# A change to a kernel

A Trainium2 kernel in raw Bass. Each change is traced through the code before it is run; then its result is given, and at the end why.

## The inputs

The reference program's inputs, by name, type and shape:

~~~text
L0_attn_a_x: float32 [4, 1024, 128]
L0_attn_a_Wk: float32 [128, 128]
L0_attn_a_Wq: float32 [128, 128]
L0_attn_a_Wv: float32 [128, 128]
L0_attn_a_Wo: float32 [128, 128]
L0_attn_a_bo: float32 [128]
L0_attn_a_kln_w: float32 [8]
L0_attn_a_kln_b: float32 [8]
L0_attn_a_qln_w: float32 [8]
L0_attn_a_qln_b: float32 [8]
L0_attn_b_ternary_factor_u: float32 [1024, 128]
L0_attn_b_ternary_factor_v: float32 [1024, 128]
L0_ffn_ln1_g: float32 [128]
L0_ffn_ln1_b: float32 [128]
L0_ffn_attn_w: float32 [128, 128]
L0_ffn_ln2_g: float32 [128]
L0_ffn_ln2_b: float32 [128]
L0_ffn_gate_w: float32 [8, 128]
L0_ffn_gate_proj: float32 [8, 512, 128]
L0_ffn_up_proj: float32 [8, 512, 128]
L0_ffn_down_proj: float32 [8, 128, 512]
~~~

## The kernel

This version passes the check below. Parts that the changes do not touch are left out, as marked.

~~~python
from contextlib import ExitStack
import concourse.bass as bass
from concourse import mybir
F32 = mybir.dt.float32
F32R = mybir.dt.float32r
BF16 = mybir.dt.bfloat16
U32 = mybir.dt.uint32
I32 = mybir.dt.int32
ALU = mybir.AluOpType
ACT = mybir.ActivationFunctionType
AX = mybir.AxisListType
P = 128
BATCH, SEQ, DIM = 4, 1024, 128
TILES = SEQ // P
ALL = BATCH * TILES
HALF = 512
# ... lines 17 to 24 left out
EXPERTS, INTER = 8, 512
# ... lines 26 to 28 left out
TOP = 2
UNROLL = 8
HALVES = 2
FULL_NB = TOP * ALL // HALVES - (EXPERTS - 1)
HALF_NB = TOP * ALL // HALVES + EXPERTS - 1
NB = TOP * ALL + EXPERTS - 1
RING = 4
ROW = DIM + 2
DUMP = TOP * ALL * P
CLEARED = range(0, NB, RING)
def scattered_by(blocks, i):
    return 16 * len(range(i, blocks, RING))
# ... lines 41 to 49 left out
def row_moments(dve, link, stats, mean, spread, work, tiles, spread_twice=None):
    even, odd = stats[:, 0:tiles, 1], stats[:, 0:tiles, 4]
    link(dve.tensor_tensor(mean, even, odd, ALU.add))
    link(dve.tensor_tensor(work, even, odd, ALU.subtract))
    link(dve.scalar_tensor_tensor(out=work, in0=work, scalar=0.25, in1=work, op0=ALU.mult, op1=ALU.mult))
    link(dve.tensor_tensor(spread, stats[:, 0:tiles, 2], stats[:, 0:tiles, 5], ALU.add))
    link(dve.scalar_tensor_tensor(out=spread, in0=spread, scalar=1.0 / DIM, in1=work, op0=ALU.mult, op1=ALU.add))
    link(dve.tensor_scalar(mean, mean, 0.5, None, ALU.mult))
    if spread_twice is not None:
        link(dve.tensor_scalar(spread_twice, spread, 1.0 + EPS, EPS * EPS, ALU.mult, ALU.add))
    return dve.tensor_scalar(spread, spread, EPS, None, ALU.add)
MOMENT_LINKS = 6
def half_columns(a):
    n = ALL // HALVES
    return slice(a * n, (a + 1) * n), slice(2 * a * n, (2 * a + 1) * n), slice((2 * a + 1) * n, (2 * a + 2) * n)
def half_moments(dve, link, k, a):
    mine, plain, twice = half_columns(a)
    return row_moments(dve, link, k["stats"][:, mine, :], k["x_mean"][:, mine], k["x_dev"][:, plain], k["x_work"][:, :],
                       ALL // HALVES, k["x_dev"][:, twice])
def half_deviations(act, k, a):
    _, plain, twice = half_columns(a)
    both = k["x_dev"][:, plain.start:twice.stop]
    return act.activation(both, both, ACT.Sqrt)
def half_scales(dve, link, k, a):
    mine, plain, twice = half_columns(a)
    both = slice(plain.start, twice.stop)
    link(dve.reciprocal(k["x_rstd"][:, both], k["x_dev"][:, both]))
    return dve.scalar_tensor_tensor(out=k["x_away"][:, mine], in0=k["x_mean"][:, mine], scalar=-1.0, in1=k["x_rstd"][:, twice],
                                    op0=ALU.mult, op1=ALU.mult)
def start_free(eng, *sems):
    for s in sems:
        eng.sem_inc(s, 1)
def clear_semaphores(nc, sems):
    with nc.Block() as block:
        @block.gpsimd
        def _(pool):
            numbers = sorted(s.num for s in sems)
            while numbers:
                n = 1
                while n < len(numbers) and numbers[n] == numbers[0] + n:
                    n += 1
                pool.sem_clear(range(numbers[0], numbers[0] + n))
                del numbers[:n]
def setup_phase(nc, d, k):
    with ExitStack() as ctx, ExitStack() as phase:
        def sb(name, shape, dt=F32):
            return ctx.enter_context(nc.sbuf_tensor(name, shape, dt))
        sems = []
        def sem(name):
            sems.append(ctx.enter_context(nc.semaphore(name)))
            return sems[-1]
        small_raw = sb("small_raw", [P, 2, DIM])
        row_twice = sb("row_twice", [P, 1])
        vec_row = sb("vec_row", [1, 4 * HD + DIM])
        ones_row = sb("ones_row", [1, P])
        vec_rows = ctx.enter_context(nc.psum_tensor("vec_rows", [P, HALF], F32))
        small_turned = ctx.enter_context(nc.psum_tensor("small_turned", [P, HALF], F32))
        row_numbers = ctx.enter_context(nc.psum_tensor("row_numbers", [P, HALF], F32))
# ... lines 108 to 115 left out
        block = phase.enter_context(nc.Block())
        @block.sync
        def _(sp):
            sp.dma_start(k["x"][:, 0:TILES * DIM].rearrange("p (n e) -> p n e", e=DIM),
                         d["x"][0].rearrange("(n p) e -> p n e", p=P)).then_inc(x_in, 16)
            for i, name in enumerate(("qln_w", "qln_b", "kln_w", "kln_b")):
# ... lines 122 to 124 left out
            for i, name in enumerate(("Wq", "Wk", "Wv")):
# ... lines 126 to 129 left out
            for i, name in enumerate(("ln1_g", "ln1_b", "ln2_g", "ln2_b")):
# ... lines 131 to 134 left out
        @block.scalar
# ... lines 136 to 139 left out
        @block.gpsimd
# ... lines 141 to 158 left out
        @block.vector
# ... lines 160 to 185 left out
        @block.tensor
# ... lines 187 to 199 left out
        phase.close()
        clear_semaphores(nc, sems)
def attention_phase(nc, d, k):
# ... lines 203 to 210 left out
    with ExitStack() as ctx, ExitStack() as phase:
        def sb(name, shape, dt=F32):
            return ctx.enter_context(nc.sbuf_tensor(name, shape, dt))
        sems = []
        def sem(name):
            sems.append(ctx.enter_context(nc.semaphore(name)))
            return sems[-1]
        stats, mean, spread, work, dev, rstd = (sb(n, [P, TILES, 6] if n == "a_stats" else [P, TILES]) for n in
# ... lines 219 to 239 left out
        banks = [ctx.enter_context(nc.psum_tensor(f"a_bank{i}", [P, HALF], F32)) for i in range(RINGS)]
        o_acc = ctx.enter_context(nc.psum_tensor("a_o_acc", [P, SEQ], F32))
        x_in, rows_clear, link_sem, var_ready, dev_ready, z_ready, stack_ready, shift_ready = (
# ... lines 243 to 249 left out
        block = phase.enter_context(nc.Block())
# ... lines 251 to 264 left out
        def max_units():
            for qt in range(TILES):
                w = (qt + 1) * P
                for part, (k0, k1) in enumerate(((0, min(w, HALF)), (HALF, w)) if w > HALF else ((0, w),)):
# ... lines 269 to 273 left out
        LAST_OF = [max(i for i, s in enumerate(SCORES) if s[0] == j) for j in range(TILES)]
        DIAGONAL = {max(i for i, s in enumerate(SCORES) if s[0] == j and s[3] == j * P): j for j in range(TILES)}
        FIRST_HIGH = min(i for i, s in enumerate(SCORES) if s[3] == HALF)
# ... lines 277 to 284 left out
        def sequence(g, prev, prep, follows):
            first_stack = 4 if g == GROUPS - 1 else 0
            begin, end, made = PLACE[first_stack + 4], 36, 0
            for i in range(SCORE_UNITS):
# ... lines 289 to 291 left out
                for step in [s for s, at in enumerate(PLACE) if at == i]:
# ... lines 293 to 313 left out
                for step in [s for s, at in enumerate(PLACE) if at == i]:
# ... lines 315 to 320 left out
                    if prep and g == 1:
                        if step < 3:
                            yield ("token_stats", "token_dev", "token_norm")[step], 0
# ... lines 324 to 369 left out
        @block.sync
        def _(sp):
            for nb in range(1, BATCH):
                sp.dma_start(k["x"][:, nb * TILES * DIM:(nb + 1) * TILES * DIM].rearrange("p (n e) -> p n e", e=DIM),
                             d["x"][nb].rearrange("(n p) e -> p n e", p=P)).then_inc(x_in, 16)
            def clear_sent(name):
                for n in CLEARED:
                    m = min(RING, NB - n)
# ... lines 378 to 393 left out
            clear_sent("f1")
# ... lines 395 to 397 left out
            for b in range(BATCH - 1):
# ... lines 399 to 401 left out
            u = Units(BATCH - 1, UNITS_BEFORE)
# ... lines 403 to 405 left out
        @block.tensor
        def _(pe):
            def turn_tiles(u, src, tiles, *made):
                out = u.next()
                u.wait_empty(pe, *made)
                for i, t in enumerate(tiles):
# ... lines 412 to 418 left out
            def turn_z(u, nb, tiles):
                pe.wait_ge(z_ready, nb + 1)
                return turn_tiles(u, lambda t: z[:, t, :], tiles)
# ... lines 422 to 473 left out
            def project_out(u, n, turned):
                out = u.next()
                u.wait_empty(pe, turned)
                for i, t in enumerate(tiles_of(n)):
# ... lines 478 to 512 left out
            z_made = {tiles[0]: turn_z(u, 0, tiles) for tiles in OPENING_TILES}
# ... lines 514 to 524 left out
            for b in range(BATCH - 1):
# ... lines 526 to 532 left out
            b, u = BATCH - 1, Units(BATCH - 1, UNITS_BEFORE)
# ... lines 534 to 538 left out
            normed = [turn_out(u, GROUPS * BATCH - 1, n) for n in range(HALVES_OF)]
# ... lines 540 to 542 left out
        @block.scalar
        def _(act):
            def token_dev(nb):
                act.wait_ge(var_ready, 2 * nb + 1)
                act.activation(dev[:, :], spread[:, :], ACT.Sqrt).then_inc(dev_ready, 1)
            def first_head_dev():
                act.wait_ge(first_var, 1)
                act.activation(qk_dev[:, :, :, 0:GROUP], qk_var[:, :, :, 0:GROUP], ACT.Sqrt).then_inc(first_dev, 1)
            def head_dev(nb, heads=slice(0, HEADS)):
                act.wait_ge(var_ready, 2 * nb + 2)
                act.activation(qk_dev[:, :, :, heads], qk_var[:, :, :, heads], ACT.Sqrt).then_inc(dev_ready, 1)
            def empty_z(u, tiles):
                src = u.next()
                u.wait_full(act)
                act.copy(zT[:, tiles[0] * P:(tiles[-1] + 1) * P], src[:, 0:len(tiles) * P]).then_inc(u.free(), 1)
# ... lines 558 to 605 left out
            for tiles in OPENING_TILES:
                empty_z(u, tiles)
# ... lines 608 to 617 left out
            for b in range(BATCH - 1):
# ... lines 619 to 623 left out
            b, u = BATCH - 1, Units(BATCH - 1, UNITS_BEFORE)
            for g in (1, 2, 3):
                group(u, b, g, True, False, g < GROUPS - 1)
            empty_out(GROUPS * BATCH - 1)
# ... lines 628 to 632 left out
        @block.gpsimd
        def _(pool):
# ... lines 635 to 698 left out
            for b in range(BATCH - 1):
# ... lines 700 to 704 left out
            b, u = BATCH - 1, Units(BATCH - 1, UNITS_BEFORE)
            for g in (1, 2, 3):
                group(u, b, g, True, False, g < GROUPS - 1)
        @block.vector
        def _(dve):
            flat_stats = k["stats"][:, :, :].rearrange("p t s -> p (t s)")
            def x_tile(nb, t):
                return k["x"][:, ds((nb * TILES + t) * DIM, DIM)]
            def token_stats(link, nb):
                if not (isinstance(nb, int) and nb == 0):
                    dve.wait_ge(x_in, 16 * (BATCH - 1))
                for t in range(TILES):
                    ins = dve.bn_stats(stats[:, t, :], x_tile(nb, t))
                link(ins)
                row_moments(dve, link, stats, mean[:, :], spread[:, :], work[:, :], TILES).then_inc(var_ready, 1)
            def token_norm(link, nb):
                dve.wait_ge(dev_ready, 2 * nb + 1)
                link(dve.reciprocal(rstd[:, :], dev[:, :]))
                for t in range(TILES):
                    ins = dve.tensor_scalar(z[:, t, :], x_tile(nb, t), mean[:, t:t + 1], rstd[:, t:t + 1], ALU.subtract, ALU.mult)
                ins.then_inc(z_ready, 1)
            def square_sums(link, nb, heads=slice(0, HEADS)):
# ... lines 727 to 731 left out
                dve.tensor_scalar(var, var, 1.0 / HD, EPS, ALU.mult, ALU.add).then_inc(var_ready, 1)
            def head_rstd(nb, heads=slice(0, HEADS)):
                dve.wait_ge(dev_ready, 2 * nb + 2)
                dve.reciprocal(qk_rstd[:, :, :, heads], qk_dev[:, :, :, heads]).then_inc(rstd_ready, 1)
            def first_group(u, link):
# ... lines 737 to 750 left out
                link(dve.reciprocal(qk_rstd[:, :, :, heads], qk_dev[:, :, :, heads]))
# ... lines 752 to 787 left out
            def normalise(u, link, g, n):
# ... lines 789 to 792 left out
                link(dve.reciprocal(o_den[:, mine, :], o[:, :, :, HD]))
# ... lines 794 to 807 left out
            def out_stats(b, n):
                for t in range(2 * n, 2 * n + 2):
                    ins = dve.bn_stats(flat_stats[:, ds((b * TILES + t) * 6, 6)], x_tile(b, t))
                if b == BATCH // HALVES - 1 and n == TILES // 2 - 1:
# ... lines 812 to 816 left out
            def group(u, link, b, g, prev, prep, follows):
                ahead, projected = (g + 1) % GROUPS, []
                for what, n in sequence(g, prev, prep, follows):
# ... lines 820 to 837 left out
                    elif what == "token_stats":
                        token_stats(link, b + 1)
# ... lines 840 to 846 left out
            token_stats(link, 0)
# ... lines 848 to 864 left out
            for b in range(BATCH - 1):
# ... lines 866 to 870 left out
            b = BATCH - 1
# ... lines 872 to 882 left out
        phase.close()
        clear_semaphores(nc, sems)
def moe_phase(nc, d, k, name, first_time, out_dram=None):
    GROUPS_ALL = ALL // GTOK
    HALF_GROUPS = GROUPS_ALL // HALVES
# ... lines 888 to 892 left out
    HALF_TILES = ALL // HALVES
    FLAT = HALF_TILES * EXPERTS
    SENT = TOP * HALF_TILES
# ... lines 896 to 899 left out
    with ExitStack() as ctx, ExitStack() as phase:
        def sb(n, shape, dt=F32):
            return ctx.enter_context(nc.sbuf_tensor(f"{name}_{n}", shape, dt))
        sems = []
        def sem(n):
            sems.append(ctx.enter_context(nc.semaphore(f"{name}_{n}")))
            return sems[-1]
        def pair(n):
            return [ctx.enter_context(nc.psum_tensor(f"{name}_{n}{i}", [P, HALF], F32)) for i in range(2)]
        LAST = ALL - TILES
        mean2, work2, spread2, dev2, rstd2 = (sb(n, [P, HALF_TILES]) for n in ("mean2", "work2", "spread2", "dev2", "rstd2"))
        h = sb("h", [P, ALL * DIM])
        y_away = sb("y_away", [P, HALF_TILES])
        norm_all = sb("norm_all", [P, ALL, ROW])
        logits, pick, other, chosen = (sb(n, [P, ALL, EXPERTS]) for n in ("logits", "pick", "other", "chosen"))
        count0, count1, place = (sb(n, [P, HALF_TILES, EXPERTS]) for n in ("count0", "count1", "place"))
# ... lines 916 to 921 left out
        beyond, places_of = sb("beyond", [P, HALF_TILES, EXPERTS]), sb("places_of", [P, TOP, HALF_TILES, EXPERTS])
        at_block = sb("at_block", [P, NB, ZONES * EXPERTS])
        expert_sum, zone, code_of = sb("expert_sum", [P, NB]), sb("zone", [P, NB]), sb("code_of", [P, NB])
        expert_of = sb("expert_of", [1, NB], I32)
# ... lines 926 to 939 left out
        y_rows = [sb(f"y_rows{i}", [P, DIM]) for i in range(RING)]
        sent_rows, back_rows = k["sent_rows", name], k["back_rows"]
        landing = [h[:, :], norm_all[:, :, :].rearrange("p t e -> p (t e)")]
        norm, normT = inner, silu
        gate, up, out = pair("gate"), pair("up"), pair("out")
        inner_turn = out
        t_turn, y_ps = (ctx.enter_context(nc.psum_tensor(f"{name}_{n}", [P, HALF], F32)) for n in ("t_turn", "y_ps"))
        tally = [t_turn, y_ps]
        raw_in = [sem(f"raw_in{i}") for i in range(RAWS)]
        weight_full, weight_hi, weight_free, down_taken = (
            sem(n) for n in ("weight_full", "weight_hi", "weight_free", "down_taken"))
        link_sem, stats_done, var_ready, dev_ready, scale_ready = (
            sem(n) for n in ("link", "stats_done", "var_ready", "dev_ready", "scale_ready"))
        last_stats, y_part, late_y_done = (sem(n) for n in ("last_stats", "y_part", "late_y_done"))
        y_done, norm_ready, turn_full, normT_ready, product_full, product_free = (
            sem(n) for n in ("y_done", "norm_ready", "turn_full", "normT_ready", "product_full", "product_free"))
        norm_kept, gap_ready, ratio_ready = (sem(n) for n in ("norm_kept", "gap_ready", "ratio_ready"))
        chosen_ready, counts_full, places_ready, table_ready, x_summed = (
            sem(n) for n in ("chosen_ready", "counts_full", "places_ready", "table_ready", "x_summed"))
        sent, scattered = (k[n, name] for n in ("sent", "scattered"))
        sems.extend(sent)
        if not first_time:
            sems.extend(scattered)
        loaded = [sem(f"loaded{i}") for i in range(UNROLL)]
        t_turned, t32_ready, goes_ready, t_hi_ready, t_lo_ready, gate_full, up_full, inner_turned, y_full, y_ready = (
            sem(n) for n in ("t_turned", "t32_ready", "goes_ready", "t_hi_ready", "t_lo_ready", "gate_full", "up_full",
                             "inner_turned", "y_full", "y_ready"))
        silu_ready, inner_ready, innerT_ready = (
            [sem(f"{n}{i}") for i in range(2)] for n in ("silu_ready", "inner_ready", "innerT_ready"))
        landed = [sem(f"landed{g}") for g in range(GROUPS_ALL)]
        first_added, token_done = sem("first_added"), sem("token_done")
        out_stored = sem("out_stored")
        weights_kept, weights_in = sem("weights_kept"), sem("weights_in")
        prepared = [*w_hi, *w_lo, w_down]
        PIECES = 2
        PIECE = UNITS * P // PIECES
        KEPT = UNITS * P // HALF
        factors_in, factors_scaled, factors_turned, factors_kept = (
# ... lines 978 to 984 stand in the diff
            e, mat = divmod(c - DOWNS, 2)
            return e, mat, slice(e * INTER, (e + 1) * INTER)
        def beside(a, turn_no, g):
            if not (a and first_time):
                return range(0)
            at = DOWNS + 2 * (turn_no * HALF_GROUPS + g)
            return range(at, at + 2)
        def groups(a):
            return range(a * HALF_GROUPS, (a + 1) * HALF_GROUPS)
        def step_of(a, turn_no, g):
            return (2 * a + turn_no) * HALF_GROUPS + g - a * HALF_GROUPS
        def tiles(a):
            return slice(a * HALF_TILES, (a + 1) * HALF_TILES)
        @block.sync
        def _(sp):
            if not first_time:
                for i, w in enumerate(prepared):
# ... lines 1002 to 1004 left out
            for c in range(CHUNKS if first_time else 0):
# ... lines 1006 to 1020 left out
            def kept_by(n):
                return KEPT * len(prepared) * (n - UNROLL) // (NB - UNROLL)
            def bring_back(a):
                sp.wait_ge(x_summed, SUM_PARTS)
                for i, s in enumerate(scattered):
                    sp.wait_ge(s, scattered_by((HALF_NB, NB)[a], i))
                rows = back_rows[0:DUMP, :].rearrange("(t p n) e -> p t n e", p=P, n=TOP)
                for g in range(HALF_GROUPS):
                    at = a * HALF_TILES + g * GTOK
                    sp.dma_start(landing[a][:, g * TOP * COLS:(g + 1) * TOP * COLS].rearrange("p (t n e) -> p t n e", n=TOP, e=DIM),
                                 rows[:, at:at + GTOK, :, :]).then_inc(landed[a * HALF_GROUPS + g], 16)
            if first_time:
                sp.wait_ge(weight_full, CHUNKS)
                for rows, src in ((slice(0, RANK), "u"), (slice(RANK, P), "v")):
                    sp.dma_start(factors[rows], d[src].rearrange("(c r) z -> r c z", r=RANK)).then_inc(factors_in, 16)
            sp.wait_ge(sent[0], 16 * SENT)
            for n in range(UNROLL):
                load(n)
            if first_time:
                sp.wait_ge(weight_free, CHUNKS - DOWNS)
                sp.wait_ge(down_taken, DOWNS)
            for n in range(UNROLL, NB):
                if n == FULL_NB:
                    sp.wait_ge(sent[1], 16 * SENT)
                sp.wait_ge(goes_ready, n - UNROLL + 1)
                load(n)
                if first_time:
                    for piece in range(kept_by(n), kept_by(n + 1)):
                        keep_weights(piece)
                if n == BACK_AFTER:
# ... lines 1051 to 1056 stand in the diff
                sp.wait_ge(token_done, GTOK * (g + 1))
                sp.dma_start(rows[:, g * GTOK:(g + 1) * GTOK, :], x[:, g * GTOK:(g + 1) * GTOK, :]).then_inc(out_stored, 16)
            if out_dram is not None:
                for g in groups(0):
                    store(g)
            if out_dram is not None:
                bring_back(1)
                for g in groups(1):
                    store(g)
                sp.wait_ge(out_stored, 16 * GROUPS_ALL)
        @block.tensor
        def _(pe):
            def turn_weight(c):
                pe.wait_ge(raw_in[c % RAWS], 16 * (c // RAWS + 1))
                if c >= DOWNS + 2:
                    pe.wait_ge(weight_free, c - 1 - DOWNS)
                elif c >= 2:
# ... lines 1074 to 1077 left out
            def head(a, turn_no):
# ... lines 1079 to 1094 left out
                for i, g in enumerate(mine):
# ... lines 1096 to 1107 left out
            def count(a):
                pe.wait_ge(chosen_ready, a + 1)
                flat = chosen[:, tiles(a), :].rearrange("p t e -> p (t e)")
# ... lines 1111 to 1115 left out
            if first_time:
# ... lines 1117 to 1119 left out
            if first_time:
# ... lines 1121 to 1125 left out
            if first_time:
# ... lines 1127 to 1167 left out
            for b in range(NB):
# ... lines 1169 to 1173 left out
                if b + 1 < NB:
# ... lines 1175 to 1183 left out
                if b + 1 < NB:
                    experts[b + 1] = expert(b + 1)
            for b in (NB - 2, NB - 1):
                turn_inner(b)
                down(b - 1, experts.pop(b - 1))
            down(NB - 1, experts.pop(NB - 1))
        @block.scalar
        def _(act):
            def normalise(g):
                a = g // HALF_GROUPS
                twice = half_columns(a)[2].start - a * HALF_TILES
# ... lines 1195 to 1197 left out
                for t in range(GTOK):
                    at = g * GTOK + t
                    ins = act.activation(norm[g % 2][:, t * DIM:(t + 1) * DIM], k["x"][:, at * DIM:(at + 1) * DIM], ACT.Identity,
                                         bias=k["x_away"][:, at:at + 1], scale=k["x_rstd"][:, twice + at:twice + at + 1])
                ins.then_inc(norm_ready, 1)
            def plain_rows(g):
                plain = half_columns(1)[1].start - HALF_TILES
                for t in range(g * GTOK, (g + 1) * GTOK):
                    ins = act.activation(h[:, t * DIM:(t + 1) * DIM], k["x"][:, t * DIM:(t + 1) * DIM], ACT.Identity,
                                         bias=y_away[:, t - HALF_TILES:t - HALF_TILES + 1], scale=k["x_rstd"][:, plain + t:plain + t + 1])
# ... lines 1208 to 1215 left out
            def head(a, turn_no):
                if turn_no:
                    act.wait_ge(var_ready, 1 + 2 * a)
                    act.activation(dev2[:, :], spread2[:, :], ACT.Sqrt).then_inc(dev_ready, 1)
# ... lines 1220 to 1225 left out
                for i, g in enumerate(mine):
                    act.wait_ge(turn_full, step_of(a, turn_no, g) + 1)
                    act.activation(normT[g % 2][:, :], gate[g % 2][:, :], ACT.Identity, bias=k["ln_cols"][:, 2 * turn_no + 1:2 * turn_no + 2],
                                   scale=k["ln_cols"][:, 2 * turn_no:2 * turn_no + 1]).then_inc(normT_ready, 1)
# ... lines 1230 to 1233 left out
                    if turn_no and not a and i == 1:
                        act.wait_ge(var_ready, 2)
                        half_deviations(act, k, 1).then_inc(dev_ready, 1)
# ... lines 1237 to 1240 left out
            if first_time:
# ... lines 1242 to 1245 left out
            if first_time:
                act.wait_ge(factors_in, 32)
                act.activation(k["uv"][:, :], k["uv"][:, :], ACT.Identity, scale=MSG_SCALE).then_inc(factors_scaled, 1)
# ... lines 1249 to 1256 left out
                    act.wait_ge(up_full, b - 1)
                act.copy(t_hi[b % 2][:, :], t32[b % 2][:, :]).then_inc(t_hi_ready, 1)
            def copy_turned(b):
                p = b % 2
                act.wait_ge(inner_turned, b + 1)
                if b >= 2:
                    act.wait_ge(y_full, b - 1)
                act.copy(innerT[p][:, :], inner_turn[p][:, :]).then_inc(innerT_ready[p], 1)
            high_rows(0)
            for b in range(NB):
                p = b % 2
                if b + 1 < NB:
                    high_rows(b + 1)
                act.wait_ge(gate_full, b + 1)
                if b >= 2:
                    act.wait_ge(inner_ready[p], b // 2)
                act.activation(silu[p][:, :], gate[p][:, :], ACT.Silu).then_inc(silu_ready[p], 1)
# ... lines 1274 to 1279 stand in the diff
                return tiles_of_x[:, g * COLS:(g + 1) * COLS].rearrange("p (t e) -> p t e", e=DIM)
            def over_row(column):
                return column.unsqueeze(2).broadcast_to([P, GTOK, DIM])
            def centre(g):
                mine = slice(g * GTOK, (g + 1) * GTOK)
                pool.tensor_tensor(by_tile(h, g), by_tile(k["x"], g), over_row(k["x_mean"][:, mine]), ALU.subtract).then_inc(y_part, 1)
            centre(0)
            for g in range(HALF_GROUPS):
                if g + 1 < HALF_GROUPS:
                    centre(g + 1)
                plain = half_columns(0)[1].start + g * GTOK
                pool.wait_ge(y_part, g + 1)
                pool.tensor_tensor(by_tile(h, g), by_tile(h, g), over_row(k["x_rstd"][:, plain:plain + GTOK]), ALU.mult).then_inc(y_done, 1)
            def send(a, j):
                t, n = a * HALF_TILES + j // TOP, j % TOP
                pool.indirect_dma_start(sent_rows[:, :], bass.IndirectOffsetOnAxis(ap=row_of[:, n, t:t + 1], axis=0),
                                        norm_all[:, t, :], None).then_inc(sent[a], 16)
            def scatter(n):
                pool.wait_ge(y_ready, n + 1)
                pool.indirect_dma_start(back_rows[:, :], bass.IndirectOffsetOnAxis(ap=goes_to[n % UNROLL][:, :], axis=0),
                                        y_rows[n % RING][:, :], None).then_inc(scattered[n % RING], 16)
# ... lines 1301 to 1303 left out
            pool.wait_ge(places_ready, HALVES)
            for j in range(LEAD):
                send(1, j)
            for n in range(NB):
# ... lines 1308 to 1316 left out
        @block.vector
        def _(dve):
# ... lines 1319 to 1322 left out
            flat_stats = k["stats"][:, :, :].rearrange("p t s -> p (t s)")
            def stats_of(src, at):
                return dve.bn_stats(flat_stats[:, ds(at * 6, 6)], src[:, ds(at * DIM, DIM)])
            def group_stats(src, g):
                for t in range(GTOK):
                    ins = stats_of(src, g * GTOK + t)
# ... lines 1329 to 1333 left out
            def first_head(a):
                for i, g in enumerate(groups(a)):
# ... lines 1336 to 1351 left out
                row_moments(dve, link, k["stats"][:, tiles(a), :], mean2[:, :], spread2[:, :], work2[:, :], HALF_TILES).then_inc(var_ready, 1)
                dve.wait_ge(dev_ready, 1 + 2 * a)
                link(dve.reciprocal(rstd2[:, :], dev2[:, :]))
            flat_logits = logits[:, :, :].rearrange("p t e -> p (t e)")
            def second_head(a):
                for i, g in enumerate(groups(a)):
# ... lines 1358 to 1362 left out
                if not a:
                    for t in range(LAST, ALL):
                        ins = stats_of(k["x"], t)
                    ins.then_inc(last_stats, 1)
                    dve.wait_ge(last_stats, 1)
                    half_moments(dve, link, k, 1).then_inc(var_ready, 1)
                for i, g in enumerate(groups(a)):
                    if not a and i == 2:
                        dve.wait_ge(dev_ready, 2)
                        link(half_scales(dve, link, k, 1))
                        mine, plain, _ = half_columns(1)
                        dve.scalar_tensor_tensor(out=y_away[:, :], in0=k["x_mean"][:, mine], scalar=-1.0, in1=k["x_rstd"][:, plain],
# ... lines 1375 to 1381 left out
            def over_experts(column):
                return column.unsqueeze(2).broadcast_to([P, HALF_TILES, EXPERTS])
            def pick_first(dst, values, top, at):
                link(dve.tensor_reduce(top, values, AX.X, ALU.max))
                link(dve.tensor_tensor(dst, values, over_experts(top), ALU.is_equal))
                ranks = rank[:, :].unsqueeze(1).broadcast_to([P, HALF_TILES, EXPERTS])
# ... lines 1388 to 1390 left out
            def route(a):
                mine = tiles(a)
# ... lines 1393 to 1402 left out
                while reach < HALF_TILES:
                    dve.tensor_copy(dst[:, 0:reach, :], src[:, 0:reach, :])
                    link(dve.tensor_tensor(dst[:, reach:, :], src[:, reach:, :], src[:, 0:HALF_TILES - reach, :], ALU.add))
                    src, dst, reach = dst, src, 2 * reach
                counts = src
                rows_of = counts[:, HALF_TILES - 1, :]
# ... lines 1409 to 1428 left out
                def over_tiles(column):
                    return column.unsqueeze(1).broadcast_to([P, HALF_TILES, EXPERTS])
# ... lines 1431 to 1442 left out
                for n, one in enumerate((ours, others)):
# ... lines 1444 to 1454 left out
                bounds = [P, NB, ZONES * EXPERTS]
                numbers = tally[a][:, 2 * FLAT:2 * FLAT + NB].unsqueeze(2).broadcast_to(bounds)
# ... lines 1457 to 1464 left out
            for a in range(HALVES):
                dve.tensor_copy(norm_all[:, tiles(a), DIM], k["sent_to"][:, tiles(a)])
            for a in range(HALVES):
# ... lines 1468 to 1474 left out
            link(dve.reciprocal(share[:, :], share[:, :]))
# ... lines 1476 to 1487 left out
            def result(b):
                dve.wait_ge(y_full, b + 1)
                if b >= RING:
                    dve.wait_ge(scattered[b % RING], 16 * (b // RING))
                dve.tensor_copy(y_rows[b % RING][:, :], y_ps[:, 0:DIM]).then_inc(y_ready, 1)
            def add_choice(a, at, t, n):
# ... lines 1494 to 1496 left out
                dve.scalar_tensor_tensor(out=xs, in0=landing[a][:, ds((TOP * at + n) * DIM, DIM)], scalar=(share, ratio)[n][:, ds(t, 1)],
                                         in1=xs, op0=ALU.mult, op1=ALU.add).then_inc((first_added, token_done)[n], 1)
            def token_stats(t):
                dve.wait_ge(token_done, t + 1)
                stats_of(k["x"], t)
            def add_beside(n):
# ... lines 1503 to 1509 left out
                else:
                    add_choice(0, t + place_in - 1, t + place_in - 1, 1)
                    if first_time and t + place_in >= 2:
                        token_stats(t + place_in - 2)
            rows_in(0)
            for b in range(NB):
                p = b % 2
                if b + 1 < NB:
                    rows_in(b + 1)
                dve.wait_ge(silu_ready[p], b // 2 + 1)
                dve.wait_ge(up_full, b + 1)
                if b >= 2:
                    dve.wait_ge(inner_turned, b - 1)
                dve.tensor_tensor(inner[p][:, :], silu[p][:, :], up[p][:, :], ALU.mult).then_inc(inner_ready[p], 1)
                if b >= 2:
                    result(b - 2)
                if ADDS_FROM <= b < ADDS_FROM + ADDS_PAIR * HALF_TILES // 2:
                    add_beside(b - ADDS_FROM)
# ... lines 1528 to 1534 stand in the diff
                    for n in range(TOP):
                        for t in range(g * GTOK, (g + 1) * GTOK):
                            add_choice(1, t - HALF_TILES, t, n)
        phase.close()
        clear_semaphores(nc, sems)
def message_phase(nc, k):
    PAIRS = TILES // 2
    SIDE = TILES // 2
    MOVES = 16
    CHANNELS = BATCH * CH
    LATE = ALL // HALVES
    GROUPS_LATE = (ALL - LATE) // GTOK
    ADDING = {(0, 0): 0, (0, 1): 1, (0, CH - 1): 2, (1, 0): 3}
    with ExitStack() as ctx, ExitStack() as phase:
        def sb(n, shape, dt=F32):
            return ctx.enter_context(nc.sbuf_tensor(f"m_{n}", shape, dt))
        sems = []
        def sem(n):
            sems.append(ctx.enter_context(nc.semaphore(f"m_{n}")))
            return sems[-1]
        def ps(n, width):
            return ctx.enter_context(nc.psum_tensor(f"m_{n}", [P, width], F32))
        mean, spread, work, dev, rstd = (sb(n, [P, ALL]) for n in ("mean", "spread", "work", "dev", "rstd"))
        swapped_uv = sb("swapped_uv", [P, CH * DIM])
        z = sb("z", [P, TILES, DIM])
        zT_hi, zT_lo = sb("zT_hi", [P, SEQ], F32R), sb("zT_lo", [P, SEQ], F32R)
# ... lines 1561 to 1571 left out
        msgT = sb("msgT", [P, SEQ])
        landing = [sb(f"landing{i}", [P, GTOK, TOP, DIM]) for i in range(2)]
        f_ps = [ps(f"f_ps{s}", SEQ) for s in range(2)]
        v2_ps, v1_ps = ps("v2_ps", HALF), ps("v1_ps", HALF)
        unit = [ps(f"unit{i}", HALF) for i in range(2)]
        link_sem, var_ready, dev_ready, z_ready, z_full, zT_high, zT_ready = (
            sem(n) for n in ("link", "var_ready", "dev_ready", "z_ready", "z_full", "zT_high", "zT_ready"))
        w_high, w_ready, uv_full, uv_taken, lo_ready, tok_full, tok_taken = (
            sem(n) for n in ("w_high", "w_ready", "uv_full", "uv_taken", "lo_ready", "tok_full", "tok_taken"))
        f_full, sig_ready, p2_done, turn_ready, p1_done = (
            sem(n) for n in ("f_full", "sig_ready", "p2_done", "turn_ready", "p1_done"))
        v2_taken, v1_taken, fin_w_ready, fin_full, msg_added, msg_full, x_added = (
            sem(n) for n in ("v2_taken", "v1_taken", "fin_w_ready", "fin_full", "msg_added", "msg_full", "x_added"))
        factors_swapped, v2_high, v1_high, fin_copied, fin_high = (
            sem(n) for n in ("factors_swapped", "v2_high", "v1_high", "fin_copied", "fin_high"))
        first_added, token_done = sem("first_added"), sem("token_done")
        half_stats, half_var, half_dev = (sem(n) for n in ("half_stats", "half_var", "half_dev"))
        landed = [sem(f"landed{i}") for i in range(2)]
        scattered = k["scattered", "f1"]
        sems.extend(scattered)
        swapped = [sem(f"swapped{i}") for i in range(2)]
        shuffled = [sem(f"shuffled{g}") for g in range(2)]
        block = phase.enter_context(nc.Block())
        def permuted(tile, h):
            return tile.rearrange("p (s q a) -> p q s a", s=TILES, a=STACK)[:, 2 * h:2 * h + 2, :, :]
        def natural(tile):
            return tile.rearrange("p (q s a) -> p q s a", q=2, a=STACK)
        def tile_of(tile, st):
            return tile[:, st * P:(st + 1) * P]
        def channels(eng, body):
            for b in range(BATCH):
                for c in range(2):
                    body(b, c, b * CH + c, c)
                with eng.Fori(1, CH // 2 - 1) as cc:
                    for p in range(2):
                        body(b, 2 * cc + p, b * CH + 2 * cc + p, p)
                for c in (CH - 2, CH - 1):
                    body(b, c, b * CH + c, c % 2)
        def first(n):
            return isinstance(n, int) and n == 0
# ... lines 1612 to 1615 left out
        @block.sync
        def _(sp):
# ... lines 1618 to 1634 left out
            for i, s in enumerate(scattered):
                sp.wait_ge(s, scattered_by(NB, i))
            for g in range(2):
                bring_back(g)
            def body(b, c, n, p):
                if b == 0 and at(c, CH - 2):
                    sp.wait_ge(token_done, 2 * GTOK)
# ... lines 1642 to 1651 left out
        @block.tensor
        def _(pe):
# ... lines 1654 to 1731 left out
            def turn_message(b):
                pe.wait_ge(msg_added, 2 * (b + 1) * CH)
                for i in range(2):
                    if b + 1 < BATCH:
# ... lines 1736 to 1742 left out
            def body(b, c, n, p):
# ... lines 1744 to 1759 left out
                    by_token(n + 1)
                forces(n, 3, p)
                onto_targets(n, 2, p)
                if not first(n):
                    if final(n):
                        message(n - 1, msg_added, 2 * (n - 2) + 1)
                    else:
                        message(n - 1, tok_taken, 2 * (n + 1) + 1)
                if at(c, CH - 2) and b + 1 < BATCH:
                    turn_z(b + 1)
            channels(pe, body)
            onto_targets(CHANNELS - 1, 3, 1)
            for g in range(2):
                onto_sources(CHANNELS - 1, g, 1)
            message(CHANNELS - 1, msg_added, 2 * (CHANNELS - 2) + 1)
            turn_message(BATCH - 1)
        @block.scalar
# ... lines 1777 to 1785 stand in the diff
                    act.copy(permuted(zT_hi[:, :], i), natural(unit[i][:, :])).then_inc(zT_high, 1)
            def empty_factors(m, p):
                if not first(m):
                    act.wait_ge(lo_ready, m)
                for i in range(2):
                    cols = slice(i * HALF, (i + 1) * HALF)
                    act.wait_ge(uv_full, 2 * m + i + 1)
                    act.copy(uv32[:, cols], unit[i][:, :])
                    act.copy(own_hi[p][:, cols], unit[i][:, :]).then_inc(uv_taken, 1)
            def empty_tokens(m, p):
                for i in range(2):
                    act.wait_ge(tok_full, 2 * m + i + 1)
                    act.copy(tok[p][:, i, :, :].rearrange("p t r -> p (t r)"), unit[i][:, :]).then_inc(tok_taken, 1)
            def sigmoids(n, j):
                act.wait_ge(f_full, 4 * n + j + 1)
                if not (first(n) and j < 2):
                    act.wait_ge(p2_done, 4 * n + j - 1)
# ... lines 1803 to 1817 left out
            def body(b, c, n, p):
                if b == 1 and at(c, CH - 2):
                    deviation(1)
# ... lines 1821 to 1833 left out
                if at(c, CH - 2) and b + 1 < BATCH:
# ... lines 1835 to 1841 left out
        @block.gpsimd
# ... lines 1843 to 1853 left out
                pool.wait_ge(fin_high, n + 1)
                pool.tensor_tensor(fin_lo[:, :, :], fin_w[:, :, :], fin_hi[:, :, :].bitcast(F32), ALU.subtract).then_inc(fin_w_ready, 1)
            low_factors(0, 0)
            pool.wait_ge(factors_swapped, 32)
            def body(b, c, n, p):
                if not first(n):
                    message_weights(n - 1, (c - 1) % CH if isinstance(c, int) else c - 1)
                if not final(n):
                    low_factors(n + 1, 1 - p)
            channels(pool, body)
            message_weights(CHANNELS - 1, CH - 1)
        @block.vector
        def _(dve):
            flat_stats = k["stats"][:, :, :].rearrange("p t s -> p (t s)")
            link = Link(dve, link_sem)
            def moments(i):
                mine = slice(i * LATE, (i + 1) * LATE)
# ... lines 1871 to 1877 stand in the diff
                done = g * GTOK + 2 * i
                for n in range(TOP):
                    for t in range(2):
                        token = LATE + done + t
                        xs = k["x"][:, token * DIM:(token + 1) * DIM]
                        if n:
                            dve.wait_ge(first_added, done + t + 1)
                        dve.scalar_tensor_tensor(out=xs, in0=landing[g % 2][:, 2 * i + t, n, :], scalar=k[("share", "ratio")[n]][:, token:token + 1],
                                                 in1=xs, op0=ALU.mult, op1=ALU.add).then_inc((first_added, token_done)[n], 1)
                for t in range(2):
                    token = LATE + done + t
# ... lines 1889 to 1904 stand in the diff
            def low_z(b):
                for i in range(2):
                    dve.wait_ge(zT_high, 2 * b + i + 1)
                    dve.tensor_tensor(permuted(zT_lo[:, :], i), natural(unit[i][:, :]), permuted(zT_hi[:, :].bitcast(F32), i),
                                      ALU.subtract).then_inc(zT_ready, 1)
            def weights(m, c, p):
                if not (isinstance(m, int) and m < 2):
                    dve.wait_ge(uv_full, 2 * m - 2)
                src = k["uvT"][:, ds(c * P, P)]
                dve.tensor_scalar(w_hi[p][:, :], src, 1.0, None, ALU.mult).then_inc(w_high, 1)
                dve.wait_ge(w_high, m + 1)
                dve.tensor_tensor(w_lo[p][:, :], src, w_hi[p][:, :].bitcast(F32), ALU.subtract).then_inc(w_ready, 1)
            def turn(n, j, s):
                g, q = j // 2, 2 * s + j % 2
                if j % 2 == 0 and s == 0 and not first(n):
                    dve.wait_ge(shuffled[g], 256 * n)
                dve.wait_ge(sig_ready, 8 * n + 2 * j + s + 1)
# ... lines 1922 to 1940 left out
            def add_to_x(b):
# ... lines 1942 to 1945 left out
                if b == BATCH - 1:
# ... lines 1947 to 1950 left out
                if b == BATCH // HALVES - 1:
# ... lines 1952 to 1956 left out
            def body(b, c, n, p):
# ... lines 1958 to 1968 left out
                if not (at(c, CH - 2) or at(c, CH - 1)) or b + 1 < BATCH:
                    weights(n + 2, (c + 2) % CH if isinstance(c, int) else c + 2, p)
                if at(c, CH - 2) and b + 1 < BATCH:
# ... lines 1972 to 1978 left out
                if late is not None:
                    done = add_experts(late, 1)
                    if late == GROUPS_LATE - 1:
                        link(done)
                        moments(1)
# ... lines 1984 to 1987 left out
                if at(c, CH - 2) and b + 1 < BATCH:
# ... lines 1989 to 1998 left out
            add_to_x(BATCH - 1)
        phase.close()
        clear_semaphores(nc, sems)
def hybrid_kernel(nc, d, out):
    def allocate(ctx, k, shapes):
        for name, (shape, dt) in shapes.items():
            k[name] = ctx.enter_context(nc.sbuf_tensor(name, shape, dt))
# ... lines 2006 to 2008 left out
    for name in ("f1", "f2"):
        k["sent_rows", name] = nc.dram_tensor(f"{name}_sent_rows", (NB * P, ROW), F32, kind="Internal").ap()
    with ExitStack() as whole:
        for name in ("f1", "f2"):
            k["sent", name] = [whole.enter_context(nc.semaphore(f"{name}_sent{i}")) for i in range(HALVES)]
            k["scattered", name] = [whole.enter_context(nc.semaphore(f"{name}_scattered{i}")) for i in range(RING)]
        allocate(whole, k, {"x": ([P, ALL * DIM], F32),
                            "stats": ([P, ALL, 6], F32),
                            "ident": ([P, P], F32), "ln_cols": ([P, 4], F32),
                            "attn_wT": ([P, DIM], F32), "gate_wT": ([P, EXPERTS], F32),
                            "x_mean": ([P, ALL], F32), "x_away": ([P, ALL], F32), "x_work": ([P, ALL // HALVES], F32),
                            "x_dev": ([P, 2 * ALL], F32), "x_rstd": ([P, 2 * ALL], F32),
# ... lines 2021 to 2033 left out
        moe_phase(nc, d, k, "f1", True)
# ... lines 2035 to 2042 left out
def kernel(**inputs):
# ... lines 2044 to 2053 left out
    out = nc.dram_tensor("out_0_dram", (BATCH, SEQ, DIM), F32, kind="ExternalOutput").ap()
# ... lines 2055 to 2057 left out
~~~

## The check

Each version is built for the chip and then run in the instruction-level simulator with its race detector on. The run must end, and the outputs must be finite and agree with the reference within bounds. A version can fail by a data race, a semaphore race, a deadlock, NaN or inf, wrong values, a read of memory that it has not written, or a refusal by the build. The simulator fills memory that was never written with NaN and refuses most reads of bytes that still belong to an earlier tile.

## Change 1, to the kernel above

~~~diff
--- before.py
+++ after.py
@@ -978,7 +978,7 @@
             sem(n) for n in ("factors_in", "factors_scaled", "factors_turned", "factors_kept"))
         factor_bank = gate + up
         factors = k["uv"][:, :].rearrange("p (c z) -> p c z", z=DIM)
-        block = phase.enter_context(nc.Block())
+        block = phase.enter_context(nc.Block(no_gpsimd_drain=first_time))
         def chunk(c):
             if c < DOWNS:
                 return c, 2, slice(c * INTER, (c + 1) * INTER)
@@ -1051,6 +1051,8 @@
                     bring_back(0)
             if first_time:
                 sp.wait_ge(weights_kept, 16 * KEPT * len(prepared))
+                for i, s in enumerate(scattered):
+                    sp.wait_ge(s, scattered_by(NB, i))
             def store(g):
                 rows = out_dram.rearrange("b (n p) e -> p (b n) e", p=P)
                 x = k["x"][:, :].rearrange("p (n e) -> p n e", e=DIM)
@@ -1274,6 +1276,9 @@
                 if b:
                     copy_turned(b - 1)
             copy_turned(NB - 1)
+            if first_time:
+                act.wait_ge(var_ready, 4)
+                act.activation(k["x_dev"][:, tiles(0)], k["x_dev"][:, tiles(0)], ACT.Sqrt).then_inc(dev_ready, 1)
         @block.gpsimd
         def _(pool):
             def by_tile(tiles_of_x, g):
@@ -1528,7 +1533,12 @@
             for b in (NB - 2, NB - 1):
                 result(b)
             if first_time:
-                token_stats(HALF_TILES - 1)
+                dve.wait_ge(token_done, HALF_TILES)
+                link(stats_of(k["x"], HALF_TILES - 1))
+                row_moments(dve, link, k["stats"][:, tiles(0), :], k["x_mean"][:, tiles(0)], k["x_dev"][:, tiles(0)], k["x_work"][:, :],
+                            HALF_TILES).then_inc(var_ready, 1)
+                dve.wait_ge(dev_ready, 4)
+                dve.reciprocal(k["x_rstd"][:, tiles(0)], k["x_dev"][:, tiles(0)])
             if not first_time:
                 for g in groups(1):
                     dve.wait_ge(landed[g], 16)
@@ -1777,9 +1787,8 @@
         def _(act):
             def deviation(i):
                 mine = slice(i * LATE, (i + 1) * LATE)
-                act.wait_ge(var_ready, i + 1)
+                act.wait_ge(var_ready, i)
                 act.activation(dev[:, mine], spread[:, mine], ACT.Sqrt).then_inc(dev_ready, 1)
-            deviation(0)
             def high_z(b):
                 for i in range(2):
                     act.wait_ge(z_full, 2 * b + i + 1)
@@ -1871,7 +1880,7 @@
                 row_moments(dve, link, k["stats"][:, mine, :], mean[:, mine], spread[:, mine], work[:, mine], LATE).then_inc(var_ready, 1)
             def scale(i):
                 mine = slice(i * LATE, (i + 1) * LATE)
-                dve.wait_ge(dev_ready, i + 1)
+                dve.wait_ge(dev_ready, i)
                 link(dve.reciprocal(rstd[:, mine], dev[:, mine]))
             def add_experts(g, i):
                 dve.wait_ge(landed[g % 2], 16 * (g // 2 + 1))
@@ -1889,16 +1898,15 @@
                     dve.wait_ge(token_done, done + t + 1)
                     ins = dve.bn_stats(flat_stats[:, token * 6:(token + 1) * 6], k["x"][:, token * DIM:(token + 1) * DIM])
                 return ins
-            moments(0)
-            scale(0)
             def normalise(b):
                 if b == BATCH // HALVES:
                     scale(1)
                 if b:
                     dve.wait_ge(z_full, 2 * b)
+                means, rstds = (k["x_mean"], k["x_rstd"]) if b < BATCH // HALVES else (mean, rstd)
                 for t in range(TILES):
                     n = b * TILES + t
-                    ins = dve.tensor_scalar(z[:, t, :], k["x"][:, n * DIM:(n + 1) * DIM], mean[:, n:n + 1], rstd[:, n:n + 1],
+                    ins = dve.tensor_scalar(z[:, t, :], k["x"][:, n * DIM:(n + 1) * DIM], means[:, n:n + 1], rstds[:, n:n + 1],
                                             ALU.subtract, ALU.mult)
                     if t % 4 == 3:
                         ins.then_inc(z_ready, 1)
~~~

### Trace

1. The diff in order.
 - 981: the `moe_phase` Block gets `no_gpsimd_drain=first_time`, so only f1 changes.
 - 1051: SP in f1 waits on every `scattered` semaphore at its full count.
 - 1276: ACT in f1 waits `var_ready` 4, takes Sqrt of `x_dev[:, 0:16]`, and increments `dev_ready`.
 - 1528: DVE in f1 replaces `token_stats(15)` with the same stats, then `row_moments` into `x_mean`/`x_dev`/`x_work`, then a reciprocal into `x_rstd[:, 0:16]`.
 - 1777: message ACT `deviation(i)` waits `var_ready` i, and `deviation(0)` goes.
 - 1871: message DVE `scale(i)` waits `dev_ready` i.
 - 1889: `moments(0)` and `scale(0)` go; `normalise` takes `k["x_mean"]`, `k["x_rstd"]` for b < 2.

2. Block flag: which Pool work could still be in flight at the end of the f1 block? The printed Pool DMAs are `send` on `sent[a]` and `scatter` on `scattered[n % RING]`. SP waits `sp.wait_ge(sent[0], 16 * SENT)` with SENT = 2*16 = 32, so 512. At n == FULL_NB it waits `sent[1]` at 512. FULL_NB = 2*32//2 - 7 = 25, and the loop runs 8..70, so that trip is reached. The sends are therefore complete before SP leaves the block.

3. Scatters: NB = 64 + 7 = 71. `scattered_by(71, i)` gives i = 0: trips 0, 4, ..., 68, which is 18, so 288; i = 1 and 2: 288; i = 3: 3, ..., 67, which is 17, so 272. The counts sum to 71. Pool issues one `scatter` per block on `scattered[n % RING]`, so the targets are the totals. The Trainium skill's DMA page says that an intermediate value tells nothing and only the full count means that the data landed. The waits are at the full counts. `y_rows` and `goes_to` reads are thus finished before their memory passes to the message phase. That replaces what the drain gave for these DMAs.

4. Could the clear after the block race with a Pool increment? `sems` holds `sent`, but `scattered` only if not first_time. `sent` is met at totals by SP. `y_part` is waited by Pool itself up to g + 1. `y_done` comes from the second Pool op on `h`, and `bring_back(0)` later lands DMAs on `h`, so the rest of the passing order must already place those ops before the landing. Lines 1308 to 1316 are left out; what is printed shows no other Pool increment. The clears are also issued by Pool after SP has joined the block's end.

5. Does the extra SP wait deadlock? It follows `sp.wait_ge(weights_kept, ...)`, after all 71 loads are issued. The last scatter needs `y_ready` 71 from DVE's `result(70)`, which needs `y_full`. SP issues nothing later in f1 except under `out_dram`, which is None there. Message SP waits on the same `scattered` at the same totals again; the values only hold, since f1 does not clear them. No cycle.

6. f1 semaphore counts. Printed `var_ready` increments: `row_moments` in half 0 (1), `half_moments(..., 1)` in half 0 (2), `row_moments` in half 1 (3). ACT waits agree: `1 + 2 * a` gives 1 and 3, and `var_ready` 2 stands before `half_deviations(act, k, 1)`. `dev_ready` likewise: 1, 2, 3, with DVE waits 1, 2, 3. The new pair is 4 and 4, each from a single increment. Deadlock question: ACT reaches its wait after `copy_turned(70)`; DVE reaches its increment after `result(70)`, which needs that copy but not the Sqrt. The chain is linear.

7. New DVE data. `dve.wait_ge(token_done, HALF_TILES)` is 16, equal to the old `token_stats(15)` bound of t + 1. `link(stats_of(...15))` waits on the last stats; tiles 0..14 were written earlier by the same engine through `token_stats(t + place_in - 2)`. `row_moments` then reads `stats[:, 0:16]`, shape [P,16] throughout: `x_work` is [P, 16], `x_mean` is [P,32] sliced 0:16, `x_dev` is [P,64] sliced 0:16. Each dependent pair inside goes through `link`; the final `tensor_scalar` carries `var_ready`. It reads `spread`, linked before. `mean` is scaled through `link` too.

8. WAR on the columns: half_columns(0) is mine 0:16, plain 0:16, twice 16:32; half 1 is plain 32:48, twice 48:64. Who still reads 0:16 late in f1? Pool `centre` reads `x_mean[0:16]` and its multiply reads `x_rstd` plain 0:16. Both write `h`, which `landing[0]` overwrites after `x_summed`; DVE reads that landing before `token_done` reaches 16. So the Pool readers are ordered before the new writes. ACT `normalise` reads `x_rstd` 16:32 and 48:64, and `plain_rows` reads 32:48. `y_away` takes `x_mean[16:32]`. No live reader of 0:16 remains.

9. ACT Sqrt in place on SBUF fp32 with immediate scale is legal. Its input arrives through `var_ready` 4, its output leaves through `dev_ready` 4, and DVE waits there before `reciprocal`. That reciprocal has no semaphore; is its read in the message phase ordered? The reader is the same DVE in a later Block, with a block end and the clear block between. The flag concerns gpsimd only, and the old `stats` write crossed the same boundary to `moments(0)`.

10. Message counts: `moments(1)` now makes `var_ready` 1, `deviation(1)` waits 1, its increment makes `dev_ready` 1, and `scale(1)` waits 1. `scale(1)` is at b == 2; `deviation(1)` is issued at b == 1, c == CH-2. The removed calls used index 0 only, and no printed line calls index 0 any more. `mean`, `spread`, `dev`, `rstd` columns 0:16 are now unwritten, but `normalise` reads them only for b >= 2, columns 16:32.

11. Do `x_mean` and `x_rstd` columns 0:16 survive until used? `normalise(0)` and `normalise(1)` read columns 0..7 and 8..15. The half-0 recomputation for f2 comes after `add_to_x` at b == BATCH // HALVES - 1 = 1, which needs batch 1's messages and hence `normalise(1)`. It runs later on the same DVE. The values equal the old ones: same stats, same 1/DIM, same EPS, and plain rather than twice columns.

12. Space does not grow. The riskiest access is Pool's undrained scatter out of `y_rows`, closed by `sp.wait_ge(s, scattered_by(NB, i))`; next is `normalise(0)` reading `x_rstd`, closed by the block end after `dev_ready` 4. The residue is the hidden Pool lines and the builder's treatment of the flag. The forecast is a pass.

Verdict before the run: it passes the check (chance of passing: 87 in 100).

### Result

The version failed with a semaphore race.

~~~text
SemaphoreRace: Pool (I-17690) drains, which waits for semaphore $101  to reach 512, the software DGE's count for the DMAs it queued on it, but the semaphore is at 0 after being decremented or cleared by Pool (I-17679) without a dma_reset: on hardware Pool is still waiting (dma_reset the semaphore before clearing it).
~~~

## Trying a fix

The message has Pool (I-17679) clear $101 and the drain I-17690 then wait for 512 on it without a `dma_reset`. In f1, `send(a, j)` queues SENT = 32 DMAs on each `sent[a]`: 16 * 32 = 512, so $101 is likely one of the two. `sems.extend(sent)` hands both to `clear_semaphores`. With `no_gpsimd_drain=first_time`, no drain precedes that clear; the plain `nc.Block()` of the clear then likely drains at its end and finds 0. SP's waits at 512 order the data, but Pool's own count stays open. A repair must keep `sent` standing until Pool has drained. `scattered` of f1 already does so, cleared by the message phase after its draining block; `sent` can follow it and the flag stays.

~~~diff
--- before.py
+++ after.py
@@ -958,6 +958,6 @@
             sem(n) for n in ("chosen_ready", "counts_full", "places_ready", "table_ready", "x_summed"))
         sent, scattered = (k[n, name] for n in ("sent", "scattered"))
-        sems.extend(sent)
         if not first_time:
+            sems.extend(sent)
             sems.extend(scattered)
         loaded = [sem(f"loaded{i}") for i in range(UNROLL)]
@@ -1599,4 +1599,5 @@
         landed = [sem(f"landed{i}") for i in range(2)]
         scattered = k["scattered", "f1"]
+        sems.extend(k["sent", "f1"])
         sems.extend(scattered)
         swapped = [sem(f"swapped{i}") for i in range(2)]
~~~

The next drain finds `sent` at 512 and `scattered` at 288 or 272, their full counts, so it can finish; the message phase clears both only after its own block. The semaphores are allocated in `whole` under separate names for f1 and f2, so holding f1's longer takes no new number and f2 starts at 0. The risk is a left-out Pool DMA of f1 on another cleared semaphore, or a later fault that this stop hid. Chance of passing: 85 in 100.

The patched version passed the check.

The run confirms that `sent` may keep its count through the f1 boundary and be cleared with `scattered` in the message phase; the patched version was not run on a chip. The patch cures the order. It keeps `no_gpsimd_drain=first_time`, but `clear_semaphores` still opens a plain `nc.Block()`, so Pool still drains there: the f1 block's own drain is gone, and the drain of the clearing block, which the original also had, now does its waiting. The try's "A repair must keep `sent` standing until Pool has drained" is too strict: the message names a `dma_reset` before the clear as another way, which was not tried. The run did not test the two hunks apart.

## Why change 1 failed

The rule comes from the message: a Pool drain waits for the count of the software DGE's DMAs queued on each semaphore, so a semaphore cleared without a `dma_reset` must not be cleared between those DMAs and the next drain. That the count was reached earlier does not help.

Before the change, the drain at the end of the f1 block came ahead of `clear_semaphores(nc, sems)` and met `sent` at its full count. The later drain of the clearing block then had nothing left to wait for.

By the message, Pool on hardware would still be waiting, so the chip would hang.

The trace in hindsight. Step 4 went wrong. It noted that "`sems` holds `sent`" and asked only whether a Pool increment could race the clear, so it took the arrival of the data as all that a drain needs. It did not look at `with nc.Block() as block:` in `clear_semaphores`, a second block that carries no flag. The 512 that step 2 computed is the very count that this block's drain wants.

Step 3's waits close the landing of the scattered bytes; Pool's queued count on `scattered` stays open, which is harmless there. Step 12 ranked the wrong place first: the scatter out of `y_rows` is closed by the new waits, and f1 does not clear `scattered`. The patched version gives `sent` that same treatment. The arithmetic of steps 2, 3, 6 and 10 recounts correctly.

To carry over. When a change drops Pool's drain from a block, list the semaphores that Pool's software-DGE DMAs raise there, and find which is cleared without a `dma_reset` before Pool's next drain, which may stand at the end of the clearing block itself. Waiting for the full count elsewhere does not make that clear safe.
